# A change to a kernel

A Trainium2 kernel in Tile. Each change is traced through the code before it is run; then its result is given, and at the end why.

## The inputs

The reference program's inputs, by name, type and shape:

~~~text
x: float32 [64, 128, 160]
ctx_2048: float32 [64, 77, 256]
fside_S_0: float32 [128]
L0_xattn_to_q_w: float32 [160, 160]
L0_xattn_to_k_w: float32 [256, 160]
L0_xattn_to_v_w: float32 [256, 160]
L0_xattn_to_k_object_w: float32 [256, 160]
L0_xattn_to_v_object_w: float32 [256, 160]
L0_xattn_to_k_others_w: float32 [256, 160]
L0_xattn_to_v_others_w: float32 [256, 160]
L0_xattn_to_k_ip_w: float32 [256, 160]
L0_xattn_to_v_ip_w: float32 [256, 160]
L0_xattn_to_out_w: float32 [160, 160]
L0_xattn_to_out_b: float32 [160]
L1_xattn_Wq: float32 [160, 160]
L1_xattn_Wk: float32 [256, 160]
L1_xattn_Wv: float32 [256, 160]
L1_xattn_Wk_ip: float32 [256, 160]
L1_xattn_Wv_ip: float32 [256, 160]
L1_xattn_Wout: float32 [160, 160]
L1_xattn_bout: float32 [160]
L2_xattn_Wq: float32 [160, 160]
L2_xattn_Wk: float32 [160, 256]
L2_xattn_Wv: float32 [160, 256]
L2_xattn_Wk_ip: float32 [160, 256]
L2_xattn_Wv_ip: float32 [160, 256]
L2_xattn_Wo: float32 [160, 160]
L2_xattn_bo: float32 [160]
L3_xattn_W_q: float32 [160, 160]
L3_xattn_W_k: float32 [256, 160]
L3_xattn_W_v: float32 [256, 160]
L3_xattn_W_k_ip: float32 [256, 160]
L3_xattn_W_v_ip: float32 [256, 160]
L3_xattn_W_out: float32 [160, 160]
L3_xattn_b_out: float32 [160]
~~~

## The kernel

This version passes the check below.

~~~python
import math
from contextlib import ExitStack
import numpy as np
import concourse.bass as bass
import concourse.tile as tile
from concourse import mybir
from concourse._compat import with_exitstack
F32 = mybir.dt.float32
F16 = mybir.dt.float16
AF = mybir.ActivationFunctionType
ALU = mybir.AluOpType
AX = mybir.AxisListType
PSUM = bass.MemoryType.PSUM
DRAM = bass.MemoryType.DRAM
H, D, C = 20, 8, 160
S, T, CE = 128, 77, 256
NIP, TT = 4, 73
NG, GH = 7, 3
GW = GH * T
SCALE = 1.0 / math.sqrt(D)
MROW = 96
KST = MROW + H
G = 4
NQ = G * S
TOK = G * T
NSTR = (3,2)
LAG = (10,12)
ACT_K = ()
PSB1 = {"A": 2, "B": 2, "M": 2}
PSB2 = {"A": 3, "B": 2, "M": 3}
def nheads(g):
    return min(GH, H - GH * g)
def tile_off(g, i):
    return 0 if i == 0 else nheads(g) * T - 128
def host_consts():
    kmask = np.zeros((72, GH), np.float32)
    for r in range(72):
        kmask[r, (r % 24) // D] = 1.0
    kind = np.zeros((H, NG, GW), np.float16)
    for h in range(H):
        g, j = divmod(h, GH)
        kind[h, g, j * T:(j + 1) * T] = -1.0
    vmask = np.zeros((128, 2, 2, 24), np.float32)
    vinit = np.zeros((128, NG, 2, 32), np.float32)
    for ty, g in ((0, 0), (1, NG - 1)):
        for i in range(2):
            for p in range(128):
                col = tile_off(g, i) + p
                if i == 1 and col < 128:
                    continue
                j = col // T
                vmask[p, ty, i, j * D:(j + 1) * D] = 1.0
    for g in range(NG):
        ty = 1 if g == NG - 1 else 0
        for i in range(2):
            for j in range(GH):
                jj = j if j < nheads(g) else 0
                vinit[:, g, i, 24 + j] = vmask[:, ty, i, jj * D]
    mv1 = np.zeros((128, H, 86), np.float16)
    mv1[:TT, :, 85] = 1.0
    vipm = np.zeros((80, H), np.float32)
    for n in range(NIP):
        for h in range(H):
            vipm[n * H + h, h] = 1.0
    ident = np.eye(128, dtype=np.float32)
    return {"c_kmask": kmask, "c_kind": kind, "c_vmask": vmask.reshape(128, -1), "c_vinit": vinit.reshape(128, -1),
            "c_mv1": mv1.reshape(128, -1), "c_vipm": vipm, "c_ident": ident, "c_ident16": ident.astype(np.float16)}
@with_exitstack
def xattn_kernel(ctx: ExitStack, tc: tile.TileContext, a: dict, out: bass.AP, layers=(0, 1, 2, 3)):
    nc = tc.nc
    x, ctx_t = a["x"], a["ctx_2048"]
    B = x.shape[0]
    NGRP = B // G
    NBT = min(B, 32)
    NA = B // NBT
    pools = {}
    def pool(name, bufs=1, space=None):
        kw = {"space": space} if space is not None else {}
        return ctx.enter_context(tc.tile_pool(name=name, bufs=bufs, **kw))
    cst = pool("cst")
    dram = pool("dram", 1, DRAM)
    pool_ps = ctx.enter_context(ExitStack())
    psum = pool_ps.enter_context(tc.tile_pool(name="psum0", bufs=2, space=PSUM))
    psb = {"M": 2}
    pro = ctx.enter_context(ExitStack())
    w = pro.enter_context(tc.tile_pool(name="wpro", bufs=2))
    def ps(tag, shape, dt=F32, name="m"):
        return psum.tile(shape, dt, name="ps_" + name, tag=tag, bufs=psb[tag])
    def ct(name, shape, dt=F32):
        return cst.tile(shape, dt, name=name, tag=name)
    ident = ct("ident", [128, 128])
    ident16 = ct("ident16", [128, 128], F16)
    kmask = ct("kmask", [72, GH])
    nc.sync.dma_start(kmask, a["c_kmask"])
    vmask = ct("vmask", [128, 2, 2, 24])
    vipm = ct("vipm", [80, H])
    fmask = ct("fmask", [S, 1])
    nc.sync.dma_start(ident, a["c_ident"])
    nc.sync.dma_start(ident16, a["c_ident16"])
    nc.sync.dma_start(vmask.rearrange("p a b c -> p (a b c)"), a["c_vmask"])
    nc.sync.dma_start(vipm, a["c_vipm"])
    nc.sync.dma_start(fmask, a["fside_S_0"].rearrange("(s o) -> s o", o=1))
    one16 = ct("one16", [128, 16, 1])
    nc.vector.memset(one16, 1.0)
    nc.scalar.preload_act_table_set("natural_log_exp_and_others")
    def load_w(W, transposed):
        kin = W.shape[1] if transposed else W.shape[0]
        nch = (kin + 127) // 128
        dst = w.tile([128, 2, C], F32, name="wld", tag="wld")
        if not transposed:
            for c in range(nch):
                n = min(128, kin - c * 128)
                nc.sync.dma_start(dst[:n, c, :], W[c * 128:c * 128 + n, :])
            return dst
        src = w.tile([128, 2, CE], F32, name="wsrc", tag="wsrc", bufs=1)
        nc.sync.dma_start(src[:, 0, :kin], W[0:128, :])
        nc.sync.dma_start(src[:32, 1, :kin], W[128:160, :])
        for c in range(nch):
            n = min(128, kin - c * 128)
            p_ = ps("M", [128, C])
            nc.tensor.transpose(p_[:n, 0:128], src[:, 0, c * 128:c * 128 + n], ident)
            nc.tensor.transpose(p_[:n, 128:160], src[:32, 1, c * 128:c * 128 + n], ident[:32, :32])
            nc.vector.tensor_copy(dst[:n, c, :], p_[:n])
        return dst
    names = {
        0: ("L0_xattn_to_q_w", "L0_xattn_to_k_w", "L0_xattn_to_v_w", "L0_xattn_to_out_w", "L0_xattn_to_out_b", False),
        1: ("L1_xattn_Wq", "L1_xattn_Wk", "L1_xattn_Wv", "L1_xattn_Wout", "L1_xattn_bout", False),
        2: ("L2_xattn_Wq", "L2_xattn_Wk", "L2_xattn_Wv", "L2_xattn_Wo", "L2_xattn_bo", True),
        3: ("L3_xattn_W_q", "L3_xattn_W_k", "L3_xattn_W_v", "L3_xattn_W_out", "L3_xattn_b_out", False),
    }
    wqh = ct("wqh", [128, 4, NG, 32], F16)
    wql = ct("wql", [128, 4, NG, 32], F16)
    wqr = ct("wqr", [96, 4, NG, 32], F16)
    for t_ in (wqh, wql, wqr):
        nc.gpsimd.memset(t_, 0.0)
    wkh = ct("wkh", [128, 2, 4 * C], F16)
    wkl = ct("wkl", [128, 2, 4 * C], F16)
    wvh = ct("wvh", [128, 2, 4 * C], F16)
    wvl = ct("wvl", [128, 2, 4 * C], F16)
    wo = ct("wo", [128, 3, 2, C])
    nc.gpsimd.memset(wo, 0.0)
    w3 = ct("w3", [128, C])
    w3r = ct("w3r", [128, G, C])
    nc.gpsimd.memset(w3r, 0.0)
    bias3 = ct("bias3", [S, C])
    def padq(t_, l, rows):
        return t_[rows, l, 0:6, 0:24], t_[rows, l, 6, 0:16]
    def gsplit(ap):
        return ap[:, 0:144].rearrange("p (g r) -> p g r", r=24), ap[:, 144:160]
    for l in (3, 0, 1, 2):
        nq, nk, nv, no, nb, tr = names[l]
        dq = load_w(a[nq], tr)
        m0, m1 = gsplit(dq[:, 0, :])
        r0, r1 = gsplit(dq[:32, 1, :])
        for (hi, lo, src_) in ((padq(wqh, l, slice(0, 128)), padq(wql, l, slice(0, 128)), (m0, m1)),):
            for k_ in range(2):
                nc.scalar.copy(hi[k_], src_[k_])
                nc.vector.tensor_tensor(lo[k_], src_[k_], hi[k_], ALU.subtract)
        rh0, rh1 = padq(wqr, l, slice(0, 32)), padq(wqr, l, slice(32, 64))
        rl = padq(wqr, l, slice(64, 96))
        for k_, src_ in enumerate((r0, r1)):
            nc.scalar.copy(rh0[k_], src_)
            nc.scalar.copy(rh1[k_], src_)
            nc.vector.tensor_tensor(rl[k_], src_, rh0[k_], ALU.subtract)
        for nm, hi, lo in ((nk, wkh, wkl), (nv, wvh, wvl)):
            dk = load_w(a[nm], tr)
            sl = slice(l * C, (l + 1) * C)
            nc.scalar.copy(hi[:, :, sl], dk)
            nc.vector.tensor_tensor(lo[:, :, sl], dk, hi[:, :, sl], ALU.subtract)
        if l == 3:
            nc.sync.dma_start(w3, a[no][0:128, :])
            for q_ in range(4):
                nc.sync.dma_start(w3r[32 * q_:32 * q_ + 32, q_, :], a[no][128:160, :])
            nc.sync.dma_start(bias3, a[nb].rearrange("(o c) -> o c", o=1).to_broadcast([S, C]))
        elif not tr:
            for g in range(NG):
                n = nheads(g) * D
                nc.sync.dma_start(wo[32 * (g % 4):32 * (g % 4) + n, l, g // 4, :], a[no][24 * g:24 * g + n, :])
            nc.sync.dma_start(wo[24:25, l, 0, :], a[nb].rearrange("(o c) -> o c", o=1))
        else:
            src = w.tile([128, 2, CE], F32, name="wsrc", tag="wsrc", bufs=1)
            nc.sync.dma_start(src[:, 0, :C], a[no][0:128, :])
            nc.sync.dma_start(src[:32, 1, :C], a[no][128:160, :])
            for g in range(NG):
                n = nheads(g) * D
                p_ = ps("M", [128, C])
                nc.tensor.transpose(p_[:n, 0:128], src[:, 0, 24 * g:24 * g + n], ident)
                nc.tensor.transpose(p_[:n, 128:160], src[:32, 1, 24 * g:24 * g + n], ident[:32, :32])
                nc.vector.tensor_copy(wo[32 * (g % 4):32 * (g % 4) + n, l, g // 4, :], p_[:n])
            nc.sync.dma_start(wo[24:25, l, 0, :], a[nb].rearrange("(o c) -> o c", o=1))
    ipnT = [ct(f"ipnT{i}", [128, 2, NA, 128], F16) for i in range(2)]
    kipd = [dram.tile([C + 8, B, NIP], F16, name=f"kipd{i}", tag=f"kipd{i}") for i in range(2)]
    vipd = dram.tile([NA, NIP, NBT, C], F32, name="vipd", tag="vipd")
    ipT = [w.tile([128, 2, NA, 128], F16, name=f"ipT{i}", bufs=1) for i in range(2)]
    if 3 in layers:
        wkip = load_w(a["L3_xattn_W_k_ip"], False)
        wvip = load_w(a["L3_xattn_W_v_ip"], False)
        wkiph = w.tile([128, 2, C], F16, name="wkiph", bufs=1)
        wkipl = w.tile([128, 2, C], F16, name="wkipl", bufs=1)
        wviph = w.tile([128, 2, C], F16, name="wviph", bufs=1)
        wvipl = w.tile([128, 2, C], F16, name="wvipl", bufs=1)
        for s_, h_, l_ in ((wkip, wkiph, wkipl), (wvip, wviph, wvipl)):
            nc.scalar.copy(h_, s_)
            nc.vector.tensor_tensor(l_, s_, h_, ALU.subtract)
        NT = NIP * NBT
        for i in range(2):
            nc.gpsimd.memset(ipT[i], 0.0)
            nc.gpsimd.memset(ipnT[i], 0.0)
        for ai in range(NA):
            ip = w.tile([128, CE], F32, name="ip", bufs=1)
            for n in range(NIP):
                nc.sync.dma_start(ip[n * NBT:(n + 1) * NBT, :], ctx_t[ai * NBT:(ai + 1) * NBT, TT + n, :])
            sq = w.tile([128, CE], F32, name="ipsq", bufs=1)
            nc.vector.tensor_tensor(sq[:NT], ip[:NT], ip[:NT], ALU.mult)
            ss = w.tile([128, 1], F32, name="ipss", bufs=1)
            nc.vector.tensor_reduce(ss[:NT], sq[:NT], AX.X, ALU.add)
            nc.vector.tensor_scalar(ss[:NT], ss[:NT], 1e-30, None, ALU.max)
            nc.scalar.activation(ss[:NT], ss[:NT], AF.Ln)
            nc.scalar.activation(ss[:NT], ss[:NT], AF.Exp, scale=0.5)
            nc.vector.tensor_scalar(ss[:NT], ss[:NT], 1e-12, None, ALU.max)
            rr = w.tile([128, 1], F32, name="iprr", bufs=1)
            nc.vector.reciprocal(rr[:NT], ss[:NT])
            ipn = w.tile([128, CE], F32, name="ipn", bufs=1)
            nc.vector.tensor_scalar(ipn[:NT], ip[:NT], rr[:NT], None, ALU.mult)
            for src_, dst_ in ((ip, ipT), (ipn, ipnT)):
                h_ = w.tile([128, 2, CE], F16, name="iphl", bufs=1)
                nc.scalar.copy(h_[:NT, 0], src_[:NT])
                nc.vector.tensor_tensor(h_[:NT, 1], src_[:NT], h_[:NT, 0], ALU.subtract)
                for i in range(2):
                    p_ = ps("M", [128, 2, 128], F16)
                    for c in range(2):
                        nc.tensor.transpose(p_[:, c, :NT], h_[:NT, i, c * 128:(c + 1) * 128], ident16[:NT, :NT])
                    nc.vector.tensor_copy(dst_[i][:, :, ai, :NT], p_[:, :, :NT])
        for m0, mn in ((0, 128), (128, 32)):
            p_ = ps("M", [128, NA, 128])
            k_ = 0
            for c in range(2):
                for wt, xt in ((wkiph, ipT[0]), (wkipl, ipT[0]), (wkiph, ipT[1])):
                    nc.tensor.matmul(p_[:mn], wt[:, c, m0:m0 + mn], xt[:, c], start=(k_ == 0), stop=(k_ == 5))
                    k_ += 1
            kh = w.tile([128, NA, NBT, NIP], F16, name="kiph", bufs=1)
            kl = w.tile([128, NA, NBT, NIP], F16, name="kipl", bufs=1)
            for ai in range(NA):
                pv_ = p_[:mn, ai, :NT].rearrange("p (n b) -> p b n", b=NBT)
                nc.scalar.copy(kh[:mn, ai], pv_)
                nc.vector.tensor_tensor(kl[:mn, ai], pv_, kh[:mn, ai], ALU.subtract)
            for i, t_ in enumerate((kh, kl)):
                fl = t_.rearrange("p a b n -> p (a b n)")
                nc.sync.dma_start(kipd[i][m0:m0 + mn].rearrange("r b n -> r (b n)"), fl[:mn])
                if mn == 32:
                    nc.sync.dma_start(kipd[i][C:C + 8].rearrange("r b n -> r (b n)"), fl[0:8])
        for ai in range(NA):
            p_ = ps("M", [128, C])
            k_ = 0
            for c in range(2):
                for wt, xt in ((wviph, ipT[0]), (wvipl, ipT[0]), (wviph, ipT[1])):
                    nc.tensor.matmul(p_, xt[:, c, ai, :], wt[:, c, :], start=(k_ == 0), stop=(k_ == 5))
                    k_ += 1
            vv = w.tile([128, C], F32, name="vipsb", bufs=1)
            nc.vector.tensor_copy(vv[:NT], p_[:NT])
            nc.sync.dma_start(vipd[ai].rearrange("n b c -> (n b) c"), vv[:NT])
    pro.close()
    pool_ps.close()
    kds = [[dram.tile([4 * C + 8, TOK], F16, name=f"kd{i}_{k}", tag=f"kd{i}_{k}") for k in range(2)] for i in range(NGRP)]
    vds = [dram.tile([TOK, 4 * C], F32, name=f"vd{i}", tag=f"vd{i}") for i in range(NGRP)]
    gds = [dram.tile([TT, 2, TOK], F16, name=f"gd{i}", tag=f"gd{i}") for i in range(NGRP)]
    xds = [dram.tile([S, G, C], F32, name=f"xd{i}", tag=f"xd{i}") for i in range(NGRP)]
    def xload(t_, src):
        nc.sync.dma_start(t_, src)
    def do_kv(gi):
        kd, vd = kds[gi], vds[gi]
        b0 = gi * G
        cf = ctx_t[b0:b0 + G].rearrange("b t f -> (b t) f")
        cx = w.tile([128, 3, CE], F32, name="cx", bufs=1)
        nc.sync.dma_start(cx[:, 0:2, :], cf[0:256].rearrange("(k p) f -> p k f", p=128))
        nc.sync.dma_start(cx[:52, 2, :], cf[256:308])
        ch = w.tile([128, 2, 3, CE], F16, name="ch", bufs=1)
        cT = [w.tile([128, 2, TOK], F16, name=f"cT{i}", bufs=1) for i in range(2)]
        for (n, sl) in ((128, slice(0, 2)), (52, slice(2, 3))):
            nc.gpsimd.tensor_copy(ch[:n, 0, sl], cx[:n, sl])
            nc.gpsimd.tensor_tensor(ch[:n, 1, sl], cx[:n, sl], ch[:n, 0, sl], ALU.subtract)
        for i in range(2):
            p_ = ps("M", [128, 2, TOK], F16, name="cT")
            for c in range(2):
                for k_, n in ((0, 128), (1, 128), (2, 52)):
                    nc.tensor.transpose(p_[:, c, k_ * 128:k_ * 128 + n], ch[:n, i, k_, c * 128:(c + 1) * 128], ident16[:n, :n])
            nc.scalar.copy(cT[i], p_)
        yield
        for m in range(5):
            p_ = ps("M", [128, TOK], name="kp")
            k_ = 0
            for c in range(2):
                for wt, xt in ((wkh, cT[0]), (wkl, cT[0]), (wkh, cT[1])):
                    nc.tensor.matmul(p_, wt[:, c, m * 128:(m + 1) * 128], xt[:, c], start=(k_ == 0), stop=(k_ == 5))
                    k_ += 1
            kh = w.tile([128, TOK], F16, name="kh")
            kl = w.tile([128, TOK], F16, name="kl")
            nc.scalar.copy(kh, p_)
            nc.vector.tensor_tensor(kl, p_, kh, ALU.subtract)
            nc.sync.dma_start(kd[0][m * 128:(m + 1) * 128, :], kh)
            nc.sync.dma_start(kd[1][m * 128:(m + 1) * 128, :], kl)
            if m == 4:
                nc.sync.dma_start(kd[0][640:648, :], kh[0:8])
                nc.sync.dma_start(kd[1][640:648, :], kl[0:8])
            yield
        for k_, n in ((0, 128), (1, 128), (2, 52)):
            vs = w.tile([128, 4 * C], F32, name="vs", bufs=1)
            for o0, on in ((0, 480), (480, 160)):
                p_ = ps("M", [128, 480], name="vp")
                i = 0
                for c in range(2):
                    for wt, xt in ((wvh, cT[0]), (wvl, cT[0]), (wvh, cT[1])):
                        nc.tensor.matmul(p_[:n, :on], xt[:, c, k_ * 128:k_ * 128 + n], wt[:, c, o0:o0 + on], start=(i == 0), stop=(i == 5))
                        i += 1
                nc.scalar.copy(vs[:n, o0:o0 + on], p_[:n, :on])
            nc.sync.dma_start(vd[k_ * 128:k_ * 128 + n, :], vs[:n])
            yield
        ai, bb = divmod(b0, NBT)
        p_ = ps("M", [TT, G, T], name="gram")
        for b in range(G):
            for part in range(2):
                k_ = 0
                for c in range(2):
                    for i, j in ((0, 0), (0, 1), (1, 0)):
                        lh = cT[i][:, c, b * T:b * T + TT]
                        if part == 0:
                            nc.tensor.matmul(p_[:, b, 0:TT], lh, cT[j][:, c, b * T:b * T + TT], start=(k_ == 0), stop=(k_ == 5))
                        else:
                            rh = ipnT[j][:, c, ai, :NIP * NBT].rearrange("p (n b) -> p n b", b=NBT)[:, :, bb + b]
                            nc.tensor.matmul(p_[:, b, TT:T], lh, rh, start=(k_ == 0), stop=(k_ == 5))
                        k_ += 1
        gg = w.tile([TT, 2, TOK], F16, name="gg", bufs=1)
        nc.scalar.copy(gg[:, 0], p_.rearrange("p b t -> p (b t)"))
        nc.vector.tensor_tensor(gg[:, 1], p_.rearrange("p b t -> p (b t)"), gg[:, 0], ALU.subtract)
        nc.sync.dma_start(gds[gi], gg)
    def nxt(lst):
        t_ = lst.pop(0)
        lst.append(t_)
        return t_
    def load_kblk(st, gi, l):
        kd, kb = kds[gi], kblks[st]
        nt = T if l < 3 else TT
        kc = w.tile([72, NG, TOK], F16, name="kc", tag="kc", bufs=1)
        for sl_, i in ((0, 0), (1, 1), (2, 0)):
            nc.sync.dma_start(kc[24 * sl_:24 * sl_ + 24], kd[i][l * C:l * C + 168, :].rearrange("(g r) t -> r g t", r=24))
        if l == 3:
            ki = w.tile([72, NG, G, NIP], F16, name="ki", tag=f"ki{st}", bufs=1)
            for sl_, i in ((0, 0), (1, 1), (2, 0)):
                nc.sync.dma_start(ki[24 * sl_:24 * sl_ + 24], kipd[i].rearrange("(g r) b n -> r g b n", r=24)[:, :, gi * G:gi * G + G, :])
        kcv = kc.rearrange("p g (b t) -> p b g t", b=G)
        for j in range(GH):
            ng = NG if j < 2 else NG - 1
            dst, src_, m_ = kb[0:72, :, 0:ng, j * T:j * T + nt], kcv[:, :, 0:ng, 0:nt], kmask[0:72, j:j + 1]
            if j in ACT_K:
                nc.scalar.activation(dst, src_, AF.Copy, scale=m_)
            else:
                nc.vector.tensor_scalar(dst, src_, m_, None, ALU.mult)
            if l == 3:
                nc.vector.tensor_scalar(kb[0:72, :, 0:ng, j * T + TT:(j + 1) * T], ki[:, 0:ng].rearrange("p g b n -> p b g n"), m_, None, ALU.mult)
        return kb
    def load_vblk(st, gi, l):
        vd, vb = vds[gi], vblks[st]
        vdv = vd.rearrange("(b t) c -> t b c", b=G)[:, :, l * C:(l + 1) * C]
        for i in range(2):
            vf = w.tile([128, G, C], F32, name="vf", bufs=2)
            if i == 0:
                nc.sync.dma_start(vf[0:77], vdv[0:77])
                nc.sync.dma_start(vf[77:128], vdv[0:51])
            else:
                nc.sync.dma_start(vf[0:51], vdv[26:77])
                nc.sync.dma_start(vf[51:128], vdv[0:77])
            for b in range(G):
                nc.gpsimd.tensor_tensor(
                    vb[:, b, 0:6, i, 0:24], vf[:, b, 0:144].rearrange("p (g r) -> p g r", r=24),
                    vmask[:, 0:1, i, :].to_broadcast([128, 6, 24]), ALU.mult)
            nc.gpsimd.tensor_tensor(vb[:, :, 6, i, 0:16], vf[:, :, 144:160], vmask[:, 1:2, i, 0:16].to_broadcast([128, G, 16]), ALU.mult)
        return vb
    def do_q(st, xs, l):
        xhl = w.tile([128, G, 352], F16, name="xhl", tag=f"xhl{st}", bufs=1)
        xT = w.tile([128, 3, NQ], F16, name="xT", tag=f"xT{st}", bufs=1)
        pA_ = ps("M", [128, 2, NQ], F16, name="xTa")
        pB_ = ps("M", [96, NQ], F16, name="xTb")
        for b2 in range(0, G, 2):
            bs = slice(b2, b2 + 2)
            nc.scalar.copy(xhl[:, bs, 0:128], xs[:, bs, 0:128])
            nc.scalar.copy(xhl[:, bs, 256:288], xs[:, bs, 128:160])
            nc.gpsimd.tensor_tensor(xhl[:, bs, 128:256], xs[:, bs, 0:128], xhl[:, bs, 0:128], ALU.subtract)
            nc.gpsimd.tensor_tensor(xhl[:, bs, 288:320], xs[:, bs, 128:160], xhl[:, bs, 256:288], ALU.subtract)
            nc.gpsimd.tensor_copy(xhl[:, bs, 320:352], xhl[:, bs, 256:288])
            for b in range(b2, b2 + 2):
                for i in range(2):
                    nc.tensor.transpose(pA_[:, i, b * S:(b + 1) * S], xhl[:, b, i * 128:(i + 1) * 128], ident16)
                nc.tensor.transpose(pB_[:, b * S:(b + 1) * S], xhl[:, b, 256:352], ident16)
        nc.scalar.copy(xT[:, 0:2], pA_)
        nc.vector.tensor_copy(xT[0:96, 2], pB_)
        yield
        qs = qss[st]
        qhl = w.tile([128, 2, 2, NQ], F16, name="qhl", tag=f"qhl{st}", bufs=1)
        for hf in range(2):
            gs = range(4 * hf, min(NG, 4 * hf + 4))
            n = 32 * len(gs)
            pq = ps("M", [128, NQ], name="q")
            for k_, (wt, rows, sl_) in enumerate(((wqh, 128, 0), (wql, 128, 0), (wqh, 128, 1), (wqr, 96, 2))):
                for g in gs:
                    c0 = 32 * (g % 4)
                    nc.tensor.matmul(pq[c0:c0 + 32, :], wt[:rows, l, g, :], xT[:rows, sl_, :], start=(k_ == 0), stop=(k_ == 3))
            nc.scalar.copy(qhl[:n, 0, hf], pq[:n])
            nc.vector.tensor_tensor(qhl[:n, 1, hf], pq[:n], qhl[:n, 0, hf], ALU.subtract)
        for gb in range(4):
            nh = 2 if gb < 3 else 1
            for slot, t_ in ((0, 0), (1, 0), (2, 1)):
                if nh == 2:
                    nc.sync.dma_start(qs[24 * slot:24 * slot + 24, gb:gb + 5:4, :], qhl[32 * gb:32 * gb + 24, t_, :, :])
                else:
                    nc.sync.dma_start(qs[24 * slot:24 * slot + 24, gb, :], qhl[32 * gb:32 * gb + 24, t_, 0, :])
        yield
    def do_max(st, qs, kb, l, ipS=None):
        nt = T if l < 3 else TT
        for b2 in range(0, G, 2):
            m16 = w.tile([128, 2, H], F16, name="m16", tag=f"m16{st}", bufs=2)
            for b in range(b2, b2 + 2):
                for i in range(4):
                    gs = range(2 * i, min(NG, 2 * i + 2))
                    nh = sum(nheads(g) for g in gs)
                    pa = ps("A", [128, 2 * GW], name="A")
                    for k_, g in enumerate(gs):
                        wd = nheads(g) * T
                        nc.tensor.matmul(pa[:, k_ * GW:k_ * GW + wd], qs[0:96, g, b * S:(b + 1) * S], kb[0:96, b, g, 0:wd], start=True, stop=True)
                    v = pa[:, 0:nh * T].rearrange("p (h t) -> p h t", t=T)
                    nc.vector.tensor_reduce(m16[:, b - b2, 6 * i:6 * i + nh], v[:, :, 0:nt], AX.X, ALU.max)
                    if ipS is not None:
                        nc.scalar.copy(ipS[:, b, 6 * i:6 * i + nh, :], v[:, :, TT:T])
                if b % 2 == 0:
                    yield
            pm = ps("M", [H, 2, S], F16, name="mT")
            for k_ in range(2):
                nc.tensor.transpose(pm[:, k_, :], m16[:, k_, :], ident16)
            mT = w.tile([H, 2 * S], F16, name="mT", tag=f"mT{st}", bufs=2)
            nc.scalar.copy(mT, pm.rearrange("p b s -> p (b s)"))
            nc.sync.dma_start(qs[MROW:KST, :, b2 * S:(b2 + 2) * S], mT[:, None, :].to_broadcast([H, NG, 2 * S]))
            yield
    def do_layer(st, gi, l, xs, xn):
        kb = load_kblk(st, gi, l)
        vb = load_vblk(st, gi, l)
        yield
        yield from do_q(st, xs, l)
        qs = qss[st]
        yield from do_max(st, qs, kb, l)
        pv = None
        for b in range(G):
            if b % 2 == 0:
                pv = nxt(pvs)
                at = w.tile([128, 2, 2, S], F32, name="at", tag=f"at{st}", bufs=1)
            for hf in range(2):
                gs = list(range(4 * hf, min(NG, 4 * hf + 4)))
                for i in range(2):
                    pb = ps("B", [128, 4, S], name="B")
                    for k_, g in enumerate(gs):
                        o = tile_off(g, i)
                        nc.tensor.matmul(pb[:, k_, :], kb[0:KST, b, g, o:o + 128], qs[0:KST, g, b * S:(b + 1) * S], start=True, stop=True)
                    P = w.tile([128, 4, S], F32, name="P", tag=f"P{st}", bufs=2)
                    nc.scalar.activation(P[:, 0:len(gs)], pb[:, 0:len(gs)], AF.Exp, scale=SCALE)
                    for k_, g in enumerate(gs):
                        c0 = 32 * (g % 4)
                        nc.tensor.matmul(pv[c0:c0 + 27, b % 2, hf, :], vb[:, b, g, i, 0:27], P[:, k_, :], start=(i == 0), stop=(i == 1))
            yield
            if b % 2 == 1:
                t1 = w.tile([128, 512], F32, name="t1", tag=f"t1{st}", bufs=1)
                nc.vector.transpose(t1, pv.rearrange("p b h s -> p (b h s)"))
                rd = w.tile([128, 16, 3], F32, name="rd", tag=f"rd{st}", bufs=2)
                tv = t1.rearrange("p (k r) -> p k r", r=32)
                nc.vector.reciprocal(rd, tv[:, :, 24:27])
                tn_ = tv[:, :, 0:24].rearrange("p k (j d) -> p k j d", d=D)
                nc.gpsimd.tensor_tensor(tn_, tn_, rd[:, :, :, None].to_broadcast([128, 16, 3, D]), ALU.mult)
                nc.vector.tensor_copy(tv[:, :, 24:25], one16)
                nc.vector.transpose(at.rearrange("p b h s -> p (b h s)"), t1)
                po = ps("M", [128, 2, C], name="out")
                for k_ in range(2):
                    nc.tensor.matmul(po[:, k_, :], at[:, k_, 0, :], wo[:, l, 0, :], start=True, stop=False)
                    nc.tensor.matmul(po[:, k_, :], at[0:96, k_, 1, :], wo[0:96, l, 1, :], start=False, stop=True)
                nc.vector.tensor_tensor(xn[:, b - 1:b + 1], po, xs[:, b - 1:b + 1], ALU.add)
                yield
    def do_layer3(st, gi, xs):
        b0 = gi * G
        ai, bb = divmod(b0, NBT)
        kb = load_kblk(st, gi, 3)
        vd = vds[gi]
        v3 = w.tile([TT, G, C], F32, name="v3", tag=f"v3{st}", bufs=1)
        nc.sync.dma_start(v3, vd.rearrange("(b t) c -> t b c", b=G)[0:TT, :, 3 * C:4 * C])
        vip = w.tile([80, G, C], F32, name="vip", tag=f"vip{st}", bufs=1)
        gg = w.tile([TT, 2, TOK], F16, name="gg", tag=f"gg{st}", bufs=1)
        nc.sync.dma_start(gg, gds[gi])
        gh, gl = (gg[:, i].rearrange("p (b t) -> p b t", b=G) for i in range(2))
        for n in range(NIP):
            srcd = vipd[ai, n, bb:bb + G, :]
            nc.sync.dma_start(vip[n * H:(n + 1) * H], srcd[None].to_broadcast([H, G, C]))
        for b in range(G):
            vv = vip[:, b].rearrange("p (h d) -> p h d", d=D)
            nc.gpsimd.tensor_tensor(vv, vv, vipm[:, :, None].to_broadcast([80, H, D]), ALU.mult)
        ipS = w.tile([128, G, H, NIP], F32, name="ipS", tag=f"ipS{st}", bufs=1)
        yield
        yield from do_q(st, xs, 3)
        qs = qss[st]
        yield from do_max(st, qs, kb, 3, ipS)
        sm = w.tile([128, G, H, 13], F32, name="sm", tag=f"sm{st}", bufs=1)
        nsq = w.tile([128, G, H], F32, name="nsq", tag=f"nsq{st}", bufs=1)
        for b in range(G):
            nc.gpsimd.tensor_tensor(xs[:, b], xs[:, b], bias3, ALU.add)
        for b in range(G):
            mh, ml = nxt(mvs)
            nc.vector.tensor_copy(mh[0:TT, :, 0:T], gh[:, b:b + 1, :].to_broadcast([TT, H, T]))
            nc.vector.tensor_copy(ml[0:TT, :, 0:T], gl[:, b:b + 1, :].to_broadcast([TT, H, T]))
            vv = v3[:, b].rearrange("p (h d) -> p h d", d=D)
            nc.gpsimd.tensor_copy(mh[0:TT, :, 77:85], vv)
            nc.gpsimd.tensor_tensor(ml[0:TT, :, 77:85], vv, mh[0:TT, :, 77:85], ALU.subtract)
            ph, pl = nxt(phl)
            PA = w.tile([128, H, TT], F32, name="PA", bufs=2)
            for i in range(4):
                gs = range(2 * i, min(NG, 2 * i + 2))
                nh = sum(nheads(g) for g in gs)
                pa = ps("A", [128, 2 * GW], name="A2")
                for k_, g in enumerate(gs):
                    wd = nheads(g) * T
                    nc.tensor.matmul(pa[:, k_ * GW:k_ * GW + wd], qs[0:KST, g, b * S:(b + 1) * S], kb[0:KST, b, g, 0:wd], start=True, stop=True)
                v = pa[:, 0:nh * T].rearrange("p (h t) -> p h t", t=T)
                nc.scalar.activation(PA[:, 6 * i:6 * i + nh, :], v[:, :, 0:TT], AF.Exp, scale=SCALE)
            yield
            for i in range(5):
                pb = ps("B", [TT, 4, S], name="B3")
                for k_ in range(4):
                    g, j = divmod(4 * i + k_, GH)
                    nc.tensor.matmul(pb[:, k_, :], kb[0:KST, b, g, j * T:j * T + TT], qs[0:KST, g, b * S:(b + 1) * S], start=True, stop=True)
                P = w.tile([TT, 4, S], F32, name="P3", bufs=2)
                nc.scalar.activation(P, pb, AF.Exp, scale=SCALE)
                hsl = slice(4 * i, 4 * i + 4)
                nc.scalar.copy(ph[0:TT, hsl], P)
                nc.gpsimd.tensor_tensor(pl[0:TT, hsl], P, ph[0:TT, hsl], ALU.subtract)
            yield
            for i in range(4):
                pk = ps("A", [128, 5, 86], name="K")
                for k_ in range(5):
                    h = 5 * i + k_
                    nc.tensor.matmul(pk[:, k_, :], ph[:, h, :], mh[:, h, :], start=True, stop=False)
                    nc.tensor.matmul(pk[:, k_, :], ph[:, h, :], ml[:, h, :], start=False, stop=False)
                    nc.tensor.matmul(pk[:, k_, :], pl[:, h, :], mh[:, h, :], start=False, stop=True)
                hsl = slice(5 * i, 5 * i + 5)
                tmp = w.tile([128, TT], F16, name="tmp", bufs=2)
                for k_ in range(5):
                    h = 5 * i + k_
                    nc.vector.scalar_tensor_tensor(tmp, pk[:, k_, 0:TT], 1.0, PA[:, h, :], ALU.mult, ALU.mult, accum_out=nsq[:, b, h:h + 1])
                nc.scalar.copy(sm[:, b, hsl, :], pk[:, :, TT:86])
            yield
        den = sm[:, :, :, 12]
        nrm = w.tile([128, G, H], F32, name="nrm", tag=f"nrm{st}", bufs=1)
        nc.vector.tensor_scalar(nsq, nsq, 1e-30, None, ALU.max)
        nc.scalar.activation(nrm, nsq, AF.Ln)
        nc.scalar.activation(nrm, nrm, AF.Exp, scale=0.5)
        nc.vector.scalar_tensor_tensor(nrm, den, 1e-12, nrm, ALU.mult, ALU.max)
        r2 = w.tile([128, G, H], F32, name="r2", tag=f"r2{st}", bufs=1)
        nc.vector.reciprocal(r2, nrm)
        u = w.tile([128, G, NIP, H], F32, name="u", tag=f"u{st}", bufs=1)
        mx = w.tile([128, G, H], F32, name="mx", tag=f"mx{st}", bufs=1)
        for b in range(G):
            nc.vector.tensor_tensor(u[:, b].rearrange("p n h -> p h n"), sm[:, b, :, 0:4], r2[:, b, :, None].to_broadcast([128, H, NIP]), ALU.mult)
            nc.vector.scalar_tensor_tensor(u[:, b].rearrange("p n h -> p h n"), ipS[:, b], 2.0 * SCALE, u[:, b].rearrange("p n h -> p h n"), ALU.mult, ALU.add)
            nc.vector.tensor_reduce(mx[:, b], u[:, b].rearrange("p n h -> p h n"), AX.X, ALU.max)
            nc.vector.tensor_tensor(u[:, b], u[:, b], mx[:, b:b + 1, :].to_broadcast([128, NIP, H]), ALU.subtract)
        nc.scalar.activation(u, u, AF.Exp, scale=0.5)
        sm2 = w.tile([128, G, H], F32, name="sm2", tag=f"sm2{st}", bufs=1)
        for b in range(G):
            nc.vector.tensor_reduce(sm2[:, b], u[:, b].rearrange("p n h -> p h n"), AX.X, ALU.add)
        rs = w.tile([128, G, H], F32, name="rs", tag=f"rs{st}", bufs=1)
        nc.vector.reciprocal(rs, sm2)
        nc.vector.tensor_scalar(rs, rs, fmask, None, ALU.mult)
        rdn = w.tile([128, G, H], F32, name="rdn", tag=f"rdn{st}", bufs=1)
        nc.vector.reciprocal(rdn, den)
        tn = w.tile([128, G, H, D], F32, name="tn", tag=f"tn{st}", bufs=1)
        for b in range(G):
            nc.vector.tensor_tensor(u[:, b], u[:, b], rs[:, b:b + 1, :].to_broadcast([128, NIP, H]), ALU.mult)
            nc.vector.tensor_tensor(tn[:, b], sm[:, b, :, 4:12], rdn[:, b, :, None].to_broadcast([128, H, D]), ALU.mult)
        yield
        pp = ps("M", [80, G, S], name="pT")
        for b in range(G):
            nc.tensor.transpose(pp[:, b, :], u[:, b].rearrange("p n h -> p (n h)"), ident)
        pT = w.tile([80, G, S], F32, name="pT", tag=f"pT{st}", bufs=1)
        nc.scalar.copy(pT, pp)
        t0 = ps("M", [128, G, S], name="t0")
        t1 = ps("M", [128, S], name="t1")
        for b in range(G):
            tb = tn[:, b].rearrange("p h d -> p (h d)")
            nc.tensor.matmul(t0[:, b, :], tb[:, 0:128], ident, start=True, stop=False)
            nc.tensor.matmul(t0[:, b, :], vip[:, b, 0:128], pT[:, b, :], start=False, stop=True)
        for b in range(G):
            tb = tn[:, b].rearrange("p h d -> p (h d)")
            nc.tensor.matmul(t1[32 * b:32 * b + 32, :], tb[:, 128:160], ident, start=True, stop=False)
        for b in range(G):
            nc.tensor.matmul(t1[32 * b:32 * b + 32, :], vip[:, b, 128:160], pT[:, b, :], start=False, stop=True)
        at0 = w.tile([128, G, S], F32, name="at0", tag=f"at0{st}", bufs=1)
        at1 = w.tile([128, S], F32, name="at1", tag=f"at1{st}", bufs=1)
        nc.scalar.copy(at0, t0)
        nc.vector.tensor_copy(at1, t1)
        yield
        for b2 in range(0, G, 2):
            po = ps("M", [128, 2, C], name="out")
            for k_ in range(2):
                b = b2 + k_
                nc.tensor.matmul(po[:, k_, :], at0[:, b, :], w3, start=True, stop=False)
                nc.tensor.matmul(po[:, k_, :], at1, w3r[:, b, :], start=False, stop=True)
            nc.vector.tensor_tensor(xs[:, b2:b2 + 2], po, xs[:, b2:b2 + 2], ALU.add)
        nc.sync.dma_start(out[gi * G:(gi + 1) * G].rearrange("b s c -> s b c"), xs)
        yield
    def run(gens, lag):
        live = list(gens)
        step = 0
        while any(s_ is not None for s_ in live):
            for st, s_ in enumerate(live):
                if s_ is None or step < lag * st:
                    continue
                try:
                    next(s_)
                except StopIteration:
                    live[st] = None
            step += 1
    def const_tiles(n, with_v):
        for i in range(n):
            kb = w.tile([128, G, NG, GW], F16, name=f"kb{i}", bufs=1)
            for b in range(G):
                (nc.gpsimd if b % 2 else nc.vector).memset(kb[:, b], 0.0)
                nc.sync.dma_start(kb[MROW:KST, b], a["c_kind"])
            kblks.append(kb)
            q_ = w.tile([128, NG, NQ], F16, name=f"qs{i}", bufs=1)
            nc.gpsimd.memset(q_, 0.0)
            qss.append(q_)
            if with_v:
                vb = w.tile([128, G, NG, 2, 32], F32, name=f"vb{i}", bufs=1)
                for b in range(G):
                    nc.sync.dma_start(vb[:, b].rearrange("p a b c -> p (a b c)"), a["c_vinit"])
                vblks.append(vb)
    kblks, vblks, qss, pvs = [], [], [], []
    with ExitStack() as p1:
        w = p1.enter_context(tc.tile_pool(name="w1", bufs=2))
        psum = p1.enter_context(tc.tile_pool(name="psum1", bufs=2, space=PSUM))
        psb = PSB1
        NS = min(NSTR[0], NGRP)
        const_tiles(NS, True)
        for i in range(2):
            p_ = psum.tile([128, 2, 2, S], F32, name=f"pv{i}", bufs=1)
            nc.vector.memset(p_, 1.0)
            pvs.append(p_)
        def stream1(st):
            for gi in range(st, NGRP, NS):
                yield from do_kv(gi)
                xs = w.tile([128, G, C], F32, name="xs", tag=f"xs{st}", bufs=2)
                nc.sync.dma_start(xs, x[gi * G:(gi + 1) * G].rearrange("b s c -> s b c"))
                for l in layers:
                    if l < 3:
                        xn = w.tile([128, G, C], F32, name="xs", tag=f"xs{st}", bufs=2)
                        yield from do_layer(st, gi, l, xs, xn)
                        xs = xn
                if 3 in layers:
                    nc.sync.dma_start(xds[gi], xs)
                else:
                    nc.sync.dma_start(out[gi * G:(gi + 1) * G].rearrange("b s c -> s b c"), xs)
        run([stream1(st) for st in range(NS)], LAG[0])
    kblks, qss, mvs, phl = [], [], [], []
    with ExitStack() as p2:
        w = p2.enter_context(tc.tile_pool(name="w2", bufs=2))
        psum = p2.enter_context(tc.tile_pool(name="psum2", bufs=2, space=PSUM))
        psb = PSB2
        NS2 = min(NSTR[1], NGRP) if 3 in layers else 0
        const_tiles(NS2, False)
        for i in range(2):
            ph = w.tile([128, H, S], F16, name=f"ph{i}", bufs=1)
            pl = w.tile([128, H, S], F16, name=f"pl{i}", bufs=1)
            nc.gpsimd.memset(ph, 0.0)
            nc.gpsimd.memset(pl, 0.0)
            phl.append((ph, pl))
            mh = w.tile([128, H, 86], F16, name=f"mh{i}", bufs=1)
            ml = w.tile([128, H, 86], F16, name=f"ml{i}", bufs=1)
            nc.sync.dma_start(mh.rearrange("p a b -> p (a b)"), a["c_mv1"])
            nc.gpsimd.memset(ml, 0.0)
            mvs.append((mh, ml))
        def stream2(st):
            for gi in range(st, NGRP, NS2):
                xs = w.tile([128, G, C], F32, name="xs", tag=f"xs{st}", bufs=2)
                nc.sync.dma_start(xs, xds[gi])
                yield from do_layer3(st, gi, xs)
        run([stream2(st) for st in range(NS2)], LAG[1])
_INS = ["x", "ctx_2048", "fside_S_0",
        "L0_xattn_to_q_w", "L0_xattn_to_k_w", "L0_xattn_to_v_w", "L0_xattn_to_out_w", "L0_xattn_to_out_b",
        "L1_xattn_Wq", "L1_xattn_Wk", "L1_xattn_Wv", "L1_xattn_Wout", "L1_xattn_bout",
        "L2_xattn_Wq", "L2_xattn_Wk", "L2_xattn_Wv", "L2_xattn_Wo", "L2_xattn_bo",
        "L3_xattn_W_q", "L3_xattn_W_k", "L3_xattn_W_v", "L3_xattn_W_k_ip", "L3_xattn_W_v_ip", "L3_xattn_W_out", "L3_xattn_b_out"]
def kernel(**inputs):
    import concourse.bacc as _bacc
    from concourse.bass_utils import run_bass_kernel_spmd as _run
    nc = _bacc.Bacc("TRN2", target_bir_lowering=False, num_devices=1)
    arrays, args = {}, {}
    feed = {n: np.ascontiguousarray(inputs[n]) for n in _INS}
    feed.update(host_consts())
    for name, v in feed.items():
        arrays[f"in_{name}"] = v
        args[name] = nc.dram_tensor(f"in_{name}", v.shape, mybir.dt.from_np(v.dtype), kind="ExternalInput").ap()
    o = nc.dram_tensor("out_0", tuple(feed["x"].shape), F32, kind="ExternalOutput").ap()
    with tile.TileContext(nc) as tc:
        xattn_kernel(tc, args, o)
    r = _run(nc, [arrays], core_ids=[0])
    return r.results[0]["out_0"]
~~~

## The check

Each version is built for the chip and then run in the instruction-level simulator with its race detector on. The run must end, and the outputs must be finite and agree with the reference within bounds. A version can fail by a data race, a semaphore race, a deadlock, NaN or inf, wrong values, a read of memory that it has not written, or a refusal by the build. The simulator fills memory that was never written with NaN and refuses most reads of bytes that still belong to an earlier tile. Tile gives a tile its slot at its first write; tiles of one tag take their slots in the order in which the code first writes them, while other ready work may be reordered; a deadlock over slots is found when the kernel is built.

## Change 1, to the kernel above

~~~diff
--- before.py
+++ after.py
@@ -24,7 +24,7 @@
 NQ = G * S
 TOK = G * T
 NSTR = (3,2)
-LAG = (10,12)
+LAG = (16,20)
 ACT_K = ()
 PSB1 = {"A": 2, "B": 2, "M": 2}
 PSB2 = {"A": 3, "B": 2, "M": 3}
~~~

### Trace

1. There is one hunk, one line: `LAG = (10,12)` becomes `(16,20)`. LAG[0] goes to `run(...)` over stream1 (3 streams, start steps 0, 16, 32). LAG[1] goes to `run(...)` over stream2 (2 streams, start steps 0, 20). No shape, pool, bank count or operand changes. What changes is the program order between streams. It matters for whatever streams share across a `yield`: `cT0`/`cT1` (bufs=1), `pvs`, `mvs`, `phl` and `PA` (bufs=2).

2. Count of resumes in stream1. `do_kv` yields 1 + 5 + 3 = 9 times, so resumes 0–8 end inside it, and resume 9 runs the Gram part and then `load_kblk`/`load_vblk`. `do_layer` yields 1 (load) + 2 (`do_q`) + 4 (`do_max`, two per b2) + 4 (one per b) + 2 (one per odd b) = 13. Three layers take resumes 9–47, so the period is 9 + 39 = 48.

3. Can two `do_kv` bodies overlap over `cT`? `cT = [w.tile(..., name=f"cT{i}", bufs=1)` is written in resume 0 and last read by the Gram matmuls in resume 9. If another stream wrote cT inside that window, its write would wait on reads that come later in the same engine orders, and the build would find a slot deadlock. The windows are stream 0 at 0–9, stream 1 at 16–25, stream 2 at 32–41, stream 0 again at 48–57, stream 1 again at 64–73. They are disjoint, since 16 divides 48 into three and the window is 10 long. The last groups keep the same phases; a finished stream only drops out. This closes on the count.

4. Other shared tags in w1 (`cx`, `ch`, `kh`, `kl`, `vs`, `gg`, `kc`, `vf`) and PSUM tags A, B, M: each is written and consumed between two yields. For example `kc` is filled and read wholly inside `load_kblk`, and `pA_`/`pB_` are copied to xT before `do_q`'s first yield. None crosses a switch of stream.

5. `pvs` holds two fixed tiles for three streams. Could `pv = nxt(pvs)` hand out one whose values are still unread? The tile is taken at an even b (resume k), filled again at k+1, and read by `nc.vector.transpose(t1, pv...)` at k+2. Tile would order such an overlap, but the values would be wrong. A fault needs two other `nxt` calls between take and read.
 Takes, modulo 48:
 stream 0: 16, 19, 29, 32, 42, 45.
 stream 1 (+16): 32, 35, 45, 0, 10, 13.
 stream 2 (+32): 0, 3, 13, 16, 26, 29.
 Merged steps: 0 (two), 3, 10, 13 (two), 16 (two), 19, 26, 29 (two), 32 (two), 35, 42, 45 (two), then 48. Distinct steps are at least 3 apart, and no step has three takes.

6. First shared trip: at step 32 stream 0 takes one tile and stream 1 the other. Both are read at 34, and the next take is at 35. Middle trip: at 45 streams 0 and 1 take one each, read at 47; at 48 streams 1 and 2 take one each, read at 50; stream 2 takes again at 51. At most one foreign take falls inside any window, so no tile is overwritten unread. The drain has fewer takes, never more.

7. Per-stream objects (`kblks[st]`, `qss[st]`, `vblks[st]`, tags ending in {st}) are indifferent to lag. The DRAM tiles `kds`, `vds`, `gds` and `xds` are per group, and phase 2's reads of `xds` follow all of phase 1 in the code.

8. Stream2: 1 + 2 + 4 + 4·3 + 3 = 22 resumes per group. Each b takes `nxt(mvs)`, `nxt(phl)` and a `PA` at k, writes ph/pl at k+1, and reads all of them in the K loop at k+2. k = 7, 10, 13, 16. Stream 1 at +20 takes at 27, 30, 33, 36, while stream 0's second group takes at 29, 32, 35, 38.

9. Do these collide? The order is 27(s1), 29(s0), 30(s1), 32(s0), 33, 35, 36, 38: strict alternation. The take at 27 is read at 29; only s0's take at 29 precedes that read in code order, and it gets the other pair. The take at 29 is read at 31, with only s1's at 30 between. Stream 0's first four takes run alone. So at most two are live.

10. `PA` with bufs=2: at 30 the tile from 27 has had its last `scalar_tensor_tensor` read at 29; at 32 the one from 29 was done at 31. Two live fit two slots, with no circular wait. `P3`, `tmp`, `kc` and tags A, B, M, including `pp`, `t0`, `t1`, finish within one resume.

11. Weighing: no slot cycle and no overwritten value was found in either phase. Memory and operands are untouched. The riskiest access is the shared `pv = nxt(pvs)`, closed by the read at k+2 against takes at least 3 steps apart, at most two per step. The forecast is a pass.

Verdict before the run: it passes the check (chance of passing: 95 in 100).

### Result

The version passed the check.

## Why change 1 passed

A near version deadlocked:

~~~text
DeadlockException: Deadlock detected!
Tile cT0_680 (needed by I-693, InstTensorCopy from kernel.py::287) is waiting for a slot of tag 'cT0' (without tag= or offset=, a tile's tag is its name) of pool 'w1' (bufs=1); all of that tag's slots are held by cT0_569.
Tile ps_vp_703 (needed by I-704, InstMatmult from kernel.py::313) is waiting for a slot of tag 'M' of pool 'psum1' (bufs=2); all of that tag's slots are held by ps_cT_686, ps_cT_694.
Tile cT1_681 (needed by I-701, InstTensorCopy from kernel.py::287) is waiting for a slot of tag 'cT1' (without tag= or offset=, a tile's tag is its name) of pool 'w1' (bufs=1); all of that tag's slots are held by cT1_570.
[cut]
~~~

From that version to this one:

~~~diff
--- before.py
+++ after.py
@@ -25,5 +25,5 @@
 TOK = G * T
 NSTR = (3,2)
-LAG = (6,6)
+LAG = (16,20)
 ACT_K = ()
 PSB1 = {"A": 2, "B": 2, "M": 2}
~~~

In the printed code the place most likely to break is `cT`, made by `w.tile([128, 2, TOK], F16, name=f"cT{i}", bufs=1)`, where all three streams share one slot per tag. It is first written by `nc.scalar.copy(cT[i], p_)` in a stream's resume 0 and last read by the Gram matmuls in resume 9. A group takes 9 + 3·13 = 48 resumes, so starts 16 apart give windows 0–9, 16–25, 32–41 and then 48–57, with no overlap.

The near version's `LAG = (6,6)` starts stream 1 at step 6, inside 0–9. Its message fits that. Tile `cT0_680` waits for the slot of `cT0_569`, likely stream 0's. The tag M slots are held by `ps_cT_686` and `ps_cT_694`, likely stream 1's transposes waiting to be copied. `ps_vp_703`, likely stream 0's next V matmul, waits for an M slot, so stream 0 never reaches the reads that would free `cT0_569`.

The deciding rule is from the code and the check's statement: a tile takes its slot at its first write, and tiles of one tag are first written in code order. `LAG` sets that order. The two `pvs` tiles and the `mvs`, `phl` and `PA` pairs also survive: no pair is taken again before its read two resumes later.

On a chip. No chip run of this version is shown, and a pass in the simulator leaves that open.

The trace in hindsight. The forecast was right. Step 3 decided it: 10-resume windows starting at 0, 16, 32 and 48 do not meet, and the near version's message names that very tag. Steps 2, 5–6 and 8–10 recount correctly: 13 resumes per layer, 48 per group, `pv` takes at 16, 19, 29, 32, 42, 45, and 22 resumes per group in stream2. No count is false. Step 3 foresaw the slot deadlock but laid it to engine order; the printed part of the message shows a cycle through the slots of tags cT0, cT1 and M, and names no engine order. The pass settles the doubts over `pvs`, `mvs` and `PA` for this run. A lag of 6 in stream2 alone was not run, and the printed part of the message names only pools w1 and psum1.

To carry over. When a change alters the start lag between interleaved streams, count the yields for which each shared single-buffer tile stays live, and check that those windows do not overlap modulo the period. For round-robin tiles, check that fewer other takes than there are tiles fall between a take and its last read.
